# A change to a kernel

A Trainium2 kernel in Tile for eight cores. Each change is traced through the code before it is run; then its result is given, and at the end why.

## The reference

~~~python
import numpy as np
import jax
import jax.numpy as jnp
def _softmax(x, axis=-1):
    return jax.nn.softmax(x, axis=axis)
def _gelu(x):
    return jax.nn.gelu(x, approximate=True)
def _silu(x):
    return jax.nn.silu(x)
def _sigmoid(x):
    return jax.nn.sigmoid(x)
def _layernorm(x, axis=-1, eps=1e-05):
    m = jnp.mean(x, axis=axis, keepdims=True)
    v = jnp.var(x, axis=axis, keepdims=True)
    return (x - m) / jnp.sqrt(v + eps)
def _scatter_add(tgt, idx, src, axis=0):
    return tgt.at[idx].add(src)
def _segment_sum(src, seg, n):
    return jax.ops.segment_sum(src, seg, n)
kernel_name = 'mk_xattn_ffn_d1_seqx_r8_9e84fe'
def setup_float32(seed: int=0):
    np.random.seed(seed)
    _w = jnp.asarray
    def _rec_inputs():
        import jax
        import jax.numpy as jnp
        _rk = jax.random.key(0)
        x = -0.0003929 + 0.9999 * jax.random.normal(jax.random.fold_in(_rk, 1), (4, 256, 256), jnp.float32)
        _lenS = 256 - jax.random.randint(jax.random.fold_in(_rk, 7), (4,), 0, max(1, 256 // 4) + 1, jnp.int32)
        _lenS2 = 256 - jax.random.randint(jax.random.fold_in(_rk, 8), (4,), 0, max(1, 256 // 4) + 1, jnp.int32)
        _ctx_1024P = jax.random.normal(jax.random.fold_in(_rk, 11), (4, 16, 128), jnp.float32)
        _ctx_1024c = jax.random.dirichlet(jax.random.fold_in(_rk, 511), 0.3 * jnp.ones((16,), jnp.float32), (4, 256))
        _ctx_1024t = jnp.einsum('bsk,bkd->bsd', _ctx_1024c, _ctx_1024P)
        _ctx_1024t = _ctx_1024t * jax.lax.rsqrt(jnp.mean(jnp.square(_ctx_1024t)) + 1e-12) * 0.953939
        ctx_1024 = 0.000227908 + 0.99994 * (_ctx_1024t + 0.3 * jax.random.normal(jax.random.fold_in(_rk, 611), (4, 256, 128), jnp.float32))
        return (x, ctx_1024)
    x, ctx_1024 = _rec_inputs()
    def _L0_xattn_setup():
        import jax, jax.numpy as jnp
        import numpy as np
        EPS = 1e-05
        def rmsnorm(x, g, eps=EPS):
            var = jnp.mean(jnp.square(x), axis=-1, keepdims=True)
            return x * jax.lax.rsqrt(var + eps) * g
        key = jax.random.key(0)
        ks = jax.random.split(key, 8)
        B, Sq, Skv = (2, 512, 64)
        dim, cdim, H, D = (256, 128, 16, 128)
        inner = H * D
        s = lambda f: 1.0 / np.sqrt(f)
        return {'hidden_states': jax.random.normal(ks[0], (B, Sq, dim), jnp.float32), 'encoder_hidden_states': jax.random.normal(ks[1], (B, Skv, cdim), jnp.float32), 'Wq': jax.random.normal(ks[2], (dim, inner), jnp.float32) * s(dim), 'Wk': jax.random.normal(ks[3], (cdim, inner), jnp.float32) * s(cdim), 'Wv': jax.random.normal(ks[4], (cdim, inner), jnp.float32) * s(cdim), 'Wo': jax.random.normal(ks[5], (inner, dim), jnp.float32) * s(inner), 'gq': jnp.ones((D,), jnp.float32), 'gk': jnp.ones((D,), jnp.float32)}
    _L0_xattn_all = _L0_xattn_setup()
    _L0_xattn_in = {k: v for k, v in _L0_xattn_all.items() if k in ('Wq', 'Wk', 'Wv', 'Wo', 'gq', 'gk')}
    del _L0_xattn_all
    def _L0_ffn_setup():
        import jax, jax.numpy as jnp
        import numpy as np
        DIM = 256
        HIDDEN = 1024
        GROUP = 64
        def _ternary_weight(w, group_size):
            wb = w.astype(jnp.bfloat16)
            wg = wb.reshape(-1, group_size)
            scale = jnp.clip(jnp.mean(jnp.abs(wg), axis=-1, keepdims=True), 1e-08, None)
            q = jnp.clip(jnp.round(wg / scale), -1.0, 1.0)
            qs = (q * scale).reshape(w.shape).astype(w.dtype)
            return w + jax.lax.stop_gradient(qs - w)
        def _rms_norm(x):
            eps = jnp.asarray(jnp.finfo(x.dtype).eps, x.dtype)
            ms = jnp.mean(jnp.square(x), axis=-1, keepdims=True)
            return x * jax.lax.rsqrt(ms + eps)
        key = jax.random.key(0)
        k_x, k_fc, k_proj = jax.random.split(key, 3)
        x = jax.random.normal(k_x, (4, 512, DIM), dtype=jnp.float32)
        W_fc = jax.random.normal(k_fc, (HIDDEN, DIM), dtype=jnp.float32) / np.sqrt(DIM)
        W_proj = jax.random.normal(k_proj, (DIM, HIDDEN), dtype=jnp.float32) / np.sqrt(HIDDEN)
        return {'x': x, 'W_fc': W_fc, 'W_proj': W_proj}
    _L0_ffn_all = _L0_ffn_setup()
    _L0_ffn_in = {k: v for k, v in _L0_ffn_all.items() if k in ('W_fc', 'W_proj')}
    del _L0_ffn_all
    return {'x': x, 'ctx_1024': ctx_1024, 'L0_xattn_Wq': _L0_xattn_in['Wq'], 'L0_xattn_Wk': _L0_xattn_in['Wk'], 'L0_xattn_Wv': _L0_xattn_in['Wv'], 'L0_xattn_Wo': _L0_xattn_in['Wo'], 'L0_xattn_gq': _L0_xattn_in['gq'], 'L0_xattn_gk': _L0_xattn_in['gk'], 'L0_ffn_W_fc': _L0_ffn_in['W_fc'], 'L0_ffn_W_proj': _L0_ffn_in['W_proj']}
def reference_float32(x, ctx_1024, L0_xattn_Wq, L0_xattn_Wk, L0_xattn_Wv, L0_xattn_Wo, L0_xattn_gq, L0_xattn_gk, L0_ffn_W_fc, L0_ffn_W_proj):
    import jax
    import jax.numpy as jnp
    def _L0_xattn_ref(hidden_states, encoder_hidden_states, Wq, Wk, Wv, Wo, gq, gk):
        import jax, jax.numpy as jnp
        import numpy as np
        EPS = 1e-05
        def rmsnorm(x, g, eps=EPS):
            var = jnp.mean(jnp.square(x), axis=-1, keepdims=True)
            return x * jax.lax.rsqrt(var + eps) * g
        B, Sq, _ = hidden_states.shape
        Skv = encoder_hidden_states.shape[1]
        D = gq.shape[0]
        H = Wq.shape[1] // D
        scale = 1.0 / np.sqrt(D)
        q = (hidden_states @ Wq).reshape(B, Sq, H, D)
        k = (encoder_hidden_states @ Wk).reshape(B, Skv, H, D)
        v = (encoder_hidden_states @ Wv).reshape(B, Skv, H, D)
        q = rmsnorm(q, gq)
        k = rmsnorm(k, gk)
        scores = jnp.einsum('bqhd,bkhd->bhqk', q, k) * scale
        attn = jax.nn.softmax(scores, axis=-1)
        out = jnp.einsum('bhqk,bkhd->bqhd', attn, v)
        out = out.reshape(B, Sq, H * D)
        return out @ Wo
    def _L0_ffn_ref(x, W_fc, W_proj):
        import jax, jax.numpy as jnp
        import numpy as np
        DIM = 256
        HIDDEN = 1024
        GROUP = 64
        def _ternary_weight(w, group_size):
            wb = w.astype(jnp.bfloat16)
            wg = wb.reshape(-1, group_size)
            scale = jnp.clip(jnp.mean(jnp.abs(wg), axis=-1, keepdims=True), 1e-08, None)
            q = jnp.clip(jnp.round(wg / scale), -1.0, 1.0)
            qs = (q * scale).reshape(w.shape).astype(w.dtype)
            return w + jax.lax.stop_gradient(qs - w)
        def _rms_norm(x):
            eps = jnp.asarray(jnp.finfo(x.dtype).eps, x.dtype)
            ms = jnp.mean(jnp.square(x), axis=-1, keepdims=True)
            return x * jax.lax.rsqrt(ms + eps)
        w1 = _ternary_weight(W_fc, GROUP)
        h = jnp.einsum('bsd,hd->bsh', x, w1)
        h = jnp.square(jax.nn.relu(h))
        hn = _rms_norm(h)
        w2 = _ternary_weight(W_proj, GROUP)
        return jnp.einsum('bsh,dh->bsd', hn, w2)
    x = x + _L0_xattn_ref(_layernorm(x, axis=-1), ctx_1024, L0_xattn_Wq, L0_xattn_Wk, L0_xattn_Wv, L0_xattn_Wo, L0_xattn_gq, L0_xattn_gk)
    x = x + _L0_ffn_ref(_layernorm(x, axis=-1), L0_ffn_W_fc, L0_ffn_W_proj)
    return x
_drawn_inputs = setup_float32
def setup_float32(seed=0):
    import zlib
    import numpy as np
    out = dict(_drawn_inputs(seed))
    spreads = {'L0_xattn_gq': (1.0, 0.2), 'L0_xattn_gk': (1.0, 0.2)}
    factors = {}
    for name, (base, spread) in spreads.items():
        noise = np.random.default_rng([zlib.crc32(name.encode()), seed]).standard_normal(out[name].shape)
        drawn = base * np.exp(spread * noise) if base else spread * noise
        out[name] = jnp.asarray(drawn.astype(out[name].dtype))
    for name, factor in factors.items():
        out[name] = (out[name] * factor).astype(out[name].dtype)
    return out
def setup_inputs():
    return {k: jnp.asarray(v).astype(jnp.bfloat16) for k, v in setup_float32(0).items()}
def reference(**inputs):
    out = reference_float32(**{k: v.astype(jnp.float32) for k, v in inputs.items()})
    return jax.tree.map(lambda v: v.astype(jnp.bfloat16), out)
~~~

## The kernel

This version passes the check below.

~~~python
import numpy as np
import concourse.bass as bass
import concourse.tile as tile
from concourse import mybir
from concourse.libnrt import (
    PhysicalAddress,
    get_dma_mask_from_physical,
    logical_to_physical_core_id,
)
F32 = mybir.dt.float32
BF16 = mybir.dt.bfloat16
ACT = mybir.ActivationFunctionType
OP = mybir.AluOpType
AX = mybir.AxisListType
ET = mybir.EngineType
ALL = ("core_a", "core_b", "hbm")
BATCH = ("core_a", "core_b")
GROUP = [list(range(8))]
P = 128
def input_shard_spec():
    return {
        "x": (BATCH, None, None),
        "ctx_1024": (BATCH, None, None),
        "L0_xattn_Wq": (None, "hbm"),
        "L0_xattn_Wk": (None, "hbm"),
        "L0_xattn_Wv": (None, "hbm"),
        "L0_xattn_Wo": ("hbm", None),
        "L0_ffn_W_fc": (ALL, None),
        "L0_ffn_W_proj": (None, ALL),
    }
def _peer(arm, rank):
    lg = arm.logical - arm.logical % 8 + rank
    phys = logical_to_physical_core_id(lg, arm.node_id_4, trn_type="TRN2")
    pa = PhysicalAddress.from_phys(phys)
    return pa, get_dma_mask_from_physical(arm.pa.phys, phys)
def _weight_sends(arm, cc, wg):
    rank = arm.logical % 8
    taken, sends = 0, []
    for q in sorted((q for q in range(8) if q != rank), key=lambda q: (q // 4 == rank // 4)):
        pa, mask = _peer(arm, q)
        free = [e for e in range(16) if (mask & ~taken) >> e & 1][:2]
        engines = sum(1 << e for e in free)
        assert len(free) == 2
        taken |= engines
        sends.append(bass.RemoteDMATransfer(
            dma_engine_mask=engines, src=wg[:, 0, :],
            dst=bass.Dst(wg[:, rank ^ q, :], rid=pa.rid, pnc=pa.pnc, write_sem=cc.sems[0].sem)))
    return sends
def _inc_to_rank0(rank):
    return 0 if rank == 0 else 16 if rank < 4 else 8
def kernel(tc, ins, outs):
    nc = tc.nc
    x, ctx = ins["x"], ins["ctx_1024"]
    Wq, Wk, Wv, Wo = (ins["L0_xattn_" + k] for k in ("Wq", "Wk", "Wv", "Wo"))
    gq, gk = ins["L0_xattn_gq"], ins["L0_xattn_gk"]
    Wfc, Wproj = ins["L0_ffn_W_fc"], ins["L0_ffn_W_proj"]
    out = outs[0]
    V, S, T, G = nc.vector, nc.scalar, nc.tensor, nc.gpsimd
    from contextlib import ExitStack
    with ExitStack() as es:
        sb = es.enter_context(tc.sbuf_pool(name="sb", bufs=1))
        pp = es.enter_context(tc.psum_pool(name="pp", bufs=8))
        def bank(name, shape, dt=F32):
            return pp.tile(shape, dt, name=name, tag="b")
        def st(name, shape, dt=BF16):
            return sb.tile(shape, dt, name=name)
        x_sb = st("x_sb", [P, 2, 256])
        c_sb = st("c_sb", [P, 2, 128])
        wq_sb = st("wq_sb", [P, 2, 1024])
        wk_sb = st("wk_sb", [P, 1024])
        wv_sb = st("wv_sb", [P, 1024])
        wo_sb = st("wo_sb", [P, 8, 256])
        wf_sb = st("wf_sb", [P, 512])
        g_sb = st("g_sb", [P, 2])
        wg = st("wg", [P, 8, 512])
        wmine = st("wmine", [P, 512])
        recv = st("recv", [P, 256])
        part = st("part", [P, 256])
        gat = st("gat", [P, 8, 256])
        es.enter_context(tc.manual_schedule(
            engines={ET.PE, ET.Activation, ET.DVE, ET.Pool, ET.SP}))
        nc.sync.dma_start(out=c_sb[:], in_=ctx[0].rearrange("(c p) d -> p c d", p=P))
        S.dma_start(out=x_sb[:], in_=x[0].rearrange("(t p) d -> p t d", p=P))
        nc.sync.dma_start(out=wk_sb[:], in_=Wk[:, :])
        wqv = Wq.rearrange("(c p) n -> p c n", p=P)
        for g in range(2):
            nc.sync.dma_start(out=wq_sb[:, :, g * 512:(g + 1) * 512],
                              in_=wqv[:, :, g * 512:(g + 1) * 512])
        S.preload_act_table_set("natural_log_exp_and_others")
        ident = st("ident", [P, P])
        ones = st("ones", [P, P])
        selw = st("selw", [P, 240])
        back = st("back", [P, 8, P])
        epsk = st("epsk", [P, 1], F32)
        epsq = st("epsq", [P, 1], F32)
        G.memset(ones[:], 1.0)
        G.affine_select(out=ident[:], in_=ones[:], pattern=[[-1, P]], compare_op=OP.is_equal,
                        fill=0.0, base=0, channel_multiplier=1)
        G.dma_start(out=g_sb[:, 0:1], in_=gq.rearrange("(p o) -> p o", o=1))
        G.dma_start(out=g_sb[:, 1:2], in_=gk.rearrange("(p o) -> p o", o=1))
        nc.sync.dma_start(out=wf_sb[:, 0:256], in_=Wfc[:, :])
        nc.sync.dma_start(out=wf_sb[:, 256:512].rearrange("p (t h) -> p t h", t=2),
                          in_=Wproj.rearrange("(t p) h -> p t h", p=P))
        nc.sync.dma_start(out=wv_sb[:], in_=Wv[:, :])
        nc.sync.dma_start(out=wo_sb[:], in_=Wo.rearrange("(h p) n -> p h n", p=P))
        G.affine_select(out=back[:], in_=ones[:].unsqueeze(1).broadcast_to([P, 8, P]),
                        pattern=[[-16, 8], [0, P]], compare_op=OP.is_equal,
                        fill=0.0, base=0, channel_multiplier=1)
        v_sb = st("v_sb", [P, 2, 8, 129])
        G.memset(v_sb[:, :, :, 128:129], 1.0)
        warm = st("warm", [P, 512])
        V.memset(warm[:], 0.0)
        V.memset(selw[:], 0.0)
        V.memset(selw[:, 112:128], 1.0)
        V.memset(epsk[:], 1e-5)
        V.memset(epsq[:], 65536.0 * 128 * 1e-10)
        half = nc.vector.partition_id() % 2
        cT = st("cT", [P, 256])
        pw = bank("pw", [P, 512])
        def spin(n):
            for _ in range(n):
                T.matmul(pw[:], warm[:, 0:P], warm[:], start=True, stop=True)
        spin(5)
        ps = bank("ps_c", [P, 256], BF16)
        for c in range(2):
            T.transpose(ps[:, c * P:(c + 1) * P], c_sb[:, c, :], ident[:])
        V.tensor_copy(cT[:], ps[:])
        spin(2)
        xsum = st("xsum", [P, 2], F32)
        xj = st("xj", [P, 2, 256])
        xn = st("xn", [P, 2, 256])
        for t in range(2):
            S.activation(xj[:, t, :], x_sb[:, t, :], ACT.Copy, accum_out=xsum[:, t:t + 1])
        for t in range(2):
            slot = 1 - half if t == 0 else half
            V.tensor_scalar(xn[:, bass.ds(slot, 1), :], x_sb[:, t:t + 1, :], 256.0, xsum[:, t:t + 1],
                            OP.mult, OP.subtract)
        xT = st("xT", [P, 2, 2, P])
        sqx = st("sqx", [P, 2, 2, P])
        kraw = st("kraw", [P, 8, 256])
        sqk = st("sqk", [P, 8, 256])
        kT = st("kT", [P, 8, 256])
        pbs = st("pbs", [P, 8, 256])
        qraw = st("qraw", [P, 2, 8, P])
        sqq = st("sqq", [P, 2, 8, P])
        qT = st("qT", [P, 2, 8, P])
        gg = st("gg", [P, 1], F32)
        rk = st("rk", [P, 256], F32)
        rkb = st("rkb", [P, 256])
        rq = st("rq", [P, 2, P], F32)
        rqb = st("rqb", [P, 2, P])
        pT = st("pT", [P, 2, 8, 2, P])
        on = st("on", [P, 2, 8, P])
        oT = st("oT", [P, 2, 8, P])
        rc = st("rc", [P, 2, 8], F32)
        HG = [(0, 3), (3, 6), (6, 8)]
        tl = {}
        def sel(h):
            return selw[:, 112 - 16 * h:240 - 16 * h]
        def x_tr(t, evac=True):
            psx = tl["psx", t] = bank("psx", [P, 2, P], BF16)
            for c in range(2):
                T.transpose(psx[:, c, :], xn[:, t, c * P:(c + 1) * P], ident[:])
            if evac:
                x_ev(t)
        def x_ev(t):
            V.tensor_copy(xT[:, t], tl["psx", t][:])
        def x_sq(t):
            G.tensor_scalar(sqx[:, t], xT[:, t], 0.5e-5, None, OP.mult)
            G.tensor_tensor(sqx[:, t], sqx[:, t], xT[:, t], OP.mult)
        def k_mm(j):
            pk = tl["pk", j] = bank("pk", [P, 2, 256])
            for i in range(2):
                h = 2 * j + i
                T.matmul(pk[:, i, :], wk_sb[:, h * P:(h + 1) * P], cT[:], start=True, stop=True)
        def k_raw(j):
            hs = slice(2 * j, 2 * j + 2)
            S.copy(kraw[:, hs, :], tl["pk", j][:])
        def k_sq(j):
            hs = slice(2 * j, 2 * j + 2)
            V.tensor_tensor(sqk[:, hs, :], kraw[:, hs, :], kraw[:, hs, :], OP.mult)
        def k_sel(j):
            if j == 0:
                tl["psk2"] = bank("psk2", [P, 256])
            for h in (2 * j, 2 * j + 1):
                T.matmul(tl["psk2"][:], sel(h), sqk[:, h, :], start=h == 0, stop=h == 7)
        def k_rs():
            S.activation(rk[:], tl["psk2"][:], ACT.Ln, bias=epsk[:], scale=1.0 / 128)
            S.activation(rkb[:], rk[:], ACT.Exp, scale=-0.5)
        def k_back(j):
            pb = tl["pbk", j] = bank("pbk", [P, 2, 256])
            for i in range(2):
                T.matmul(pb[:, i, :], back[:, 2 * j + i, :], rkb[:], start=True, stop=True)
        def k_scale(j):
            hs = slice(2 * j, 2 * j + 2)
            V.scalar_tensor_tensor(kT[:, hs, :], tl["pbk", j][:], gg[:], kraw[:, hs, :],
                                   OP.mult, OP.mult)
        def k_pbs(j):
            hs = slice(2 * j, 2 * j + 2)
            S.activation(pbs[:, hs, :], tl["pbk", j][:], ACT.Copy, scale=gg[:])
        def k_scale_s(j):
            hs = slice(2 * j, 2 * j + 2)
            V.tensor_tensor(kT[:, hs, :], pbs[:, hs, :], kraw[:, hs, :], OP.mult)
        def q_mm(t, g):
            pq = tl["pq", t, g] = bank("pq", [P, 4, P])
            for j in range(4):
                h = 4 * g + j
                for c in range(2):
                    T.matmul(pq[:, j, :], wq_sb[:, c, h * P:(h + 1) * P], xT[:, t, c, :],
                             start=c == 0, stop=c == 1)
        def q_raw(t, g):
            S.copy(qraw[:, t, 4 * g:4 * g + 4, :], tl["pq", t, g][:])
        def q_sq(t, g, eng):
            gs = slice(4 * g, 4 * g + 4)
            eng.tensor_tensor(sqq[:, t, gs, :], qraw[:, t, gs, :], qraw[:, t, gs, :], OP.mult)
        def q_sel(t, g):
            if g == 0:
                tl["psq2", t] = bank("psq2", [P, P])
                for c in range(2):
                    T.matmul(tl["psq2", t][:], ones[:], sqx[:, t, c, :], start=c == 0, stop=False)
            for h in range(4 * g, 4 * g + 4):
                T.matmul(tl["psq2", t][:], sel(h), sqq[:, t, h, :], start=False, stop=h == 7)
        def q_rs(t):
            S.activation(rq[:, t], tl["psq2", t][:], ACT.Ln, bias=epsq[:])
            S.activation(rqb[:, t], rq[:, t], ACT.Exp, scale=-0.5)
        def q_back(t, g):
            pb = tl["pbq", t, g] = bank("pbq", [P, 4, P])
            for j in range(4):
                T.matmul(pb[:, j, :], back[:, 4 * g + j, :], rqb[:, t], start=True, stop=True)
        def q_scale(t, g):
            gs = slice(4 * g, 4 * g + 4)
            V.tensor_tensor(qT[:, t, gs, :], tl["pbq", t, g][:], qraw[:, t, gs, :], OP.mult)
        def v_mm(c, s):
            pv = tl["pv", c, s] = bank("pv", [P, 4, P])
            T.matmul(pv[:], cT[:, c * P:(c + 1) * P], wv_sb[:, s * 512:(s + 1) * 512],
                     start=True, stop=True)
        def v_ev(c, s, eng):
            dst = v_sb[:, c, 4 * s:4 * s + 4, 0:128]
            if eng is S:
                S.copy(dst, tl["pv", c, s][:])
            else:
                V.tensor_copy(dst, tl["pv", c, s][:])
        def s_mm(t, j):
            pS = tl["pS", t, j] = bank("pS", [P, 2, 2, P])
            for i in range(2):
                h = 2 * j + i
                for c in range(2):
                    T.matmul(pS[:, i, c, :], kT[:, h, c * P:(c + 1) * P], qT[:, t, h, :],
                             start=True, stop=True)
        def s_exp(t, j):
            S.activation(pT[:, t, 2 * j:2 * j + 2], tl["pS", t, j][:], ACT.Exp)
        pe = st("pe", [P, 256])
        nmx = st("nmx", [P, 1], F32)
        def flag():
            G.tensor_tensor(gab[:], g_sb[:, 0:1], g_sb[:, 1:2], OP.mult)
            G.tensor_tensor(gab[:], gab[:], gab[:], OP.mult)
            G.tensor_reduce(gmx[:], gab[:], AX.C, OP.max)
            G.tensor_scalar(gflag[:], gmx[:], 25.0, None, OP.is_gt)
        def true_max(t):
            for h in range(8):
                sn = bank("sn", [P, 256])
                T.matmul(sn[:], qT[:, t, h, :], kT[:, h, :], start=True, stop=True)
                V.tensor_reduce(nmx[:], sn[:], AX.X, OP.max)
                V.tensor_scalar(nmx[:], nmx[:], -1.0, None, OP.mult)
                S.activation(pe[:], sn[:], ACT.Exp, bias=nmx[:])
                pn = bank("pn", [P, 2, P], BF16)
                for c in range(2):
                    T.transpose(pn[:, c, :], pe[:, c * P:(c + 1) * P], ident[:])
                V.tensor_copy(pT[:, t, h], pn[:])
        def guard():
            with tc.If(unsafe != 0):
                true_max(0)
                true_max(1)
                for k in range(3):
                    av(0, k)
                    o_norm(0, k)
                    o_tr(0, k)
                    o_ev(0, k, V)
                    wo(0, k)
                S.copy(part[:], tl["po", 0][:])
        def av(t, k):
            a, b = HG[k]
            pa = tl["pa", t, k] = bank("pa", [P, b - a, 129])
            for h in range(a, b):
                for c in range(2):
                    T.matmul(pa[:, h - a, :], pT[:, t, h, c, :], v_sb[:, c, h, :],
                             start=c == 0, stop=c == 1)
        def o_norm(t, k):
            a, b = HG[k]
            pa = tl["pa", t, k]
            V.reciprocal(rc[:, t, a:b], pa[:, :, 128])
            V.tensor_tensor(on[:, t, a:b, :], pa[:, :, 0:128],
                            rc[:, t, a:b].unsqueeze(2).broadcast_to([P, b - a, P]), OP.mult)
        def o_tr(t, k):
            a, b = HG[k]
            pt = tl["pt", t, k] = bank("pt", [P, b - a, P], BF16)
            for h in range(a, b):
                T.transpose(pt[:, h - a, :], on[:, t, h, :], ident[:])
        def o_ev(t, k, eng):
            a, b = HG[k]
            if eng is S:
                S.copy(oT[:, t, a:b, :], tl["pt", t, k][:])
            else:
                V.tensor_copy(oT[:, t, a:b, :], tl["pt", t, k][:])
        def wo(t, k):
            if k == 0:
                tl["po", t] = bank("po", [P, 256])
            a, b = HG[k]
            for h in range(a, b):
                T.matmul(tl["po", t][:], oT[:, t, h, :], wo_sb[:, h, :], start=h == 0, stop=h == 7)
        w3 = wf_sb[:].rearrange("p (g e) -> p g e", e=64)
        sc = st("sc", [P, 8], F32)
        scb = st("scb", [P, 8])
        thr = st("thr", [P, 8], F32)
        wu = st("wu", [P, 2, 8, 64], F32)
        wp = st("wp", [P, 2, 8, 64])
        wn = st("wn", [P, 8, 64])
        wt = st("wt", [P, 8, 64])
        wtf = wt[:].rearrange("p g e -> p (g e)")
        bc8 = [P, 8, 64]
        def w_scale():
            V.tensor_reduce(sc[:], w3, AX.X, OP.add, apply_absolute_value=True)
        def w_quant():
            G.tensor_scalar(scb[:], sc[:], 1.0 / 64, 1e-8, OP.mult, OP.max)
            G.tensor_scalar(thr[:], scb[:], 0.501953125, None, OP.mult)
            G.tensor_tensor(wu[:, 0], w3, thr[:].unsqueeze(2).broadcast_to(bc8), OP.subtract)
            G.tensor_tensor(wu[:, 1], w3, thr[:].unsqueeze(2).broadcast_to(bc8), OP.add)
            G.tensor_scalar(wp[:, 0], wu[:, 0], 0.0, None, OP.is_gt)
            G.tensor_scalar(wp[:, 1], wu[:, 1], 0.0, None, OP.is_lt)
            G.tensor_tensor(wn[:], wp[:, 0], wp[:, 1], OP.subtract)
            G.tensor_tensor(wt[:], wn[:], scb[:].unsqueeze(2).broadcast_to(bc8), OP.mult)
        def w_tr():
            psw = tl["psw"] = bank("psw", [P, 512], BF16)
            for i in range(4):
                T.transpose(psw[:, i * P:(i + 1) * P], wtf[:, i * P:(i + 1) * P], ident[:])
        gab = st("gab", [P, 1], F32)
        gmx = st("gmx", [1, 1], F32)
        gflag = st("gflag", [1, 1], mybir.dt.int32)
        G.memset(gat[:], 0.0)
        cc = es.enter_context(tc.collective(
            replica_groups=GROUP, shared_outs=[wg[:], recv[:], gat[:]], sems=3))
        k_mm(0)
        k_mm(1)
        x_tr(0)
        x_sq(0)
        x_tr(1, False)
        k_mm(2)
        k_mm(3)
        k_raw(0)
        k_raw(1)
        k_sq(0)
        x_ev(1)
        x_sq(1)
        flag()
        q_mm(0, 0)
        q_mm(0, 1)
        V.tensor_tensor(gg[:], g_sb[:, 0:1], g_sb[:, 1:2], OP.mult)
        k_raw(2)
        k_sq(1)
        k_sel(0)
        k_raw(3)
        k_sq(2)
        k_sel(1)
        q_raw(0, 0)
        k_sq(3)
        k_sel(2)
        k_sel(3)
        q_raw(0, 1)
        k_rs()
        q_sq(0, 0, V)
        w_scale()
        w_quant()
        q_sq(0, 1, V)
        q_sel(0, 0)
        v_mm(0, 0)
        v_mm(1, 0)
        v_ev(0, 0, S)
        v_ev(1, 0, S)
        q_mm(1, 0)
        k_back(0)
        k_back(1)
        k_scale(0)
        k_pbs(1)
        q_sel(0, 1)
        q_rs(0)
        k_back(2)
        k_back(3)
        k_scale_s(1)
        k_scale(2)
        unsafe = nc.values_load(gflag[:], engines=[ET.PE, ET.Activation, ET.DVE],
                                min_val=0, max_val=1)
        q_mm(1, 1)
        q_back(0, 0)
        q_back(0, 1)
        q_scale(0, 0)
        k_pbs(3)
        q_raw(1, 0)
        q_raw(1, 1)
        s_mm(0, 0)
        s_exp(0, 0)
        s_mm(0, 1)
        s_exp(0, 1)
        k_scale_s(3)
        q_sq(1, 0, V)
        q_scale(0, 1)
        q_sel(1, 0)
        s_mm(0, 2)
        s_mm(0, 3)
        s_exp(0, 2)
        q_sq(1, 1, V)
        q_sel(1, 1)
        q_rs(1)
        s_exp(0, 3)
        v_mm(0, 1)
        v_mm(1, 1)
        v_ev(0, 1, S)
        v_ev(1, 1, S)
        av(0, 0)
        o_norm(0, 0)
        q_back(1, 0)
        q_back(1, 1)
        q_scale(1, 0)
        s_mm(1, 0)
        s_exp(1, 0)
        s_mm(1, 1)
        s_exp(1, 1)
        q_scale(1, 1)
        av(0, 1)
        o_norm(0, 1)
        av(0, 2)
        s_mm(1, 2)
        s_exp(1, 2)
        o_norm(0, 2)
        s_mm(1, 3)
        s_exp(1, 3)
        w_tr()
        o_tr(0, 0)
        o_ev(0, 0, V)
        o_tr(0, 1)
        o_ev(0, 1, V)
        S.copy(wmine[:], tl["psw"][:])
        o_tr(0, 2)
        o_ev(0, 2, V)
        wo(0, 0)
        wo(0, 1)
        wo(0, 2)
        S.copy(part[:], tl["po", 0][:])
        inc = cc.remote_dma_broadcast_einops(
            wg[:], wmine[:], remote_sem=cc.sems[0], repeat="R p f -> S p R f")
        guard()
        for arm in tc.SwitchCoreId([ET.Pool], n=256):
            pa_, mask = _peer(arm, (arm.logical % 8) ^ 1)
            cc.remote_dma(recv[:], part[:], remote_sem=cc.sems[1], pid=pa_.pnc,
                          routing_id=pa_.rid, dma_engine_mask=mask)
        cc.wait_inc(cc.sems[1], 16, acquire=[recv[:]])
        av(1, 0)
        o_norm(1, 0)
        av(1, 1)
        o_norm(1, 1)
        o_tr(1, 0)
        o_ev(1, 0, S)
        av(1, 2)
        o_norm(1, 2)
        o_tr(1, 1)
        o_ev(1, 1, S)
        wo(1, 0)
        o_tr(1, 2)
        o_ev(1, 2, V)
        wo(1, 1)
        wo(1, 2)
        xr = st("xr", [P, 1, 256], F32)
        V.tensor_tensor(xr[:], x_sb[:, bass.ds(half, 1), :], recv[:].unsqueeze(1), OP.add)
        po1 = tl["po", 1]
        xr = st("xr", [P, 1, 256], F32)
        V.tensor_tensor(xr[:], x_sb[:, bass.ds(half, 1), :], recv[:].unsqueeze(1), OP.add)
        x2 = st("x2", [P, 256], F32)
        x2s = st("x2s", [P, 1], F32)
        V.tensor_tensor_reduce(x2[:], po1[:], xr[:, 0, :], 1.0, 0.0, OP.add, OP.add, x2s[:])
        xn2 = st("xn2", [P, 256])
        xT2 = st("xT2", [P, 2, P])
        V.tensor_scalar(xn2[:], x2[:], 256.0, x2s[:], OP.mult, OP.subtract)
        psx2 = bank("psx2", [P, 2, P], BF16)
        for c in range(2):
            T.transpose(psx2[:, c, :], xn2[:, c * P:(c + 1) * P], ident[:])
        V.tensor_copy(xT2[:], psx2[:])
        cc.wait_inc(cc.sems[0], inc, acquire=[wg[:]])
        st2 = st("st2", [P, 6], F32)
        mv2 = st("mv2", [P, 2], F32)
        be = st("be", [P, 1], F32)
        rl = st("rl", [P, 8, P])
        h2 = st("h2", [P, 8, P])
        ph = [None] * 4
        def f1(k):
            ph[k] = bank("ph", [P, 2, P])
            for i in range(2):
                for c in range(2):
                    T.matmul(ph[k][:, i, :], wg[:, 2 * k + i, c * P:(c + 1) * P], xT2[:, c, :],
                             start=c == 0, stop=c == 1)
            ks = slice(2 * k, 2 * k + 2)
            S.activation(rl[:, ks, :], ph[k][:], ACT.Relu, scale=1.0 / 256)
            V.tensor_tensor(h2[:, ks, :], rl[:, ks, :], rl[:, ks, :], OP.mult)
        py = bank("py", [P, 256])
        pg = bank("pg", [P, P])
        def f2(k):
            for r in (2 * k, 2 * k + 1):
                T.matmul(py[:], h2[:, r, :], wg[:, r, 256:512], start=r == 0, stop=r == 7)
        def gram(k):
            for r in (2 * k, 2 * k + 1):
                T.matmul(pg[:], h2[:, r, :], h2[:, r, :], start=r == 0, stop=r == 7)
        f1(0)
        V.bn_stats(st2[:], x2[:])
        V.bn_aggr(mv2[:], st2[:])
        V.tensor_scalar(be[:], mv2[:, 1:2], 1e-5, None, OP.add)
        V.scalar_tensor_tensor(be[:], be[:], float(np.finfo(np.float32).eps), be[:],
                               OP.mult, OP.mult)
        f1(1)
        gram(0)
        f1(2)
        gram(1)
        f1(3)
        f2(0)
        gram(2)
        f2(1)
        gram(3)
        f2(2)
        f2(3)
        dg = st("dg", [P, P], F32)
        ss = st("ss", [P, 1], F32)
        rf = st("rf", [P, 1], F32)
        V.tensor_tensor_reduce(dg[:], pg[:], ident[:], 1.0, 0.0, OP.mult, OP.add, ss[:])
        S.activation(rf[:], ss[:], ACT.Ln, bias=be[:], scale=1.0 / 1024)
        S.activation(rf[:], rf[:], ACT.Exp, scale=-0.5)
        V.scalar_tensor_tensor(gat[:, 0, :], py[:], rf[:], x2[:], OP.mult, OP.add)
        for arm in tc.SwitchCoreId([ET.Pool], n=256):
            rank = arm.logical % 8
            if rank == 0:
                cc.wait_inc(cc.sems[2], sum(map(_inc_to_rank0, range(8))), acquire=[gat[:]])
            else:
                pa_, mask = _peer(arm, 0)
                assert bin(mask).count("1") == _inc_to_rank0(rank)
                cc.remote_dma(gat[:, rank, :], gat[:, 0, :], remote_sem=cc.sems[2], pid=pa_.pnc,
                              routing_id=pa_.rid, dma_engine_mask=mask)
        ov = out[:, :, :].flatten().rearrange("(r p d) -> p r d", p=P, d=256)
        nc.sync.dma_start(out=ov[:, 0:4, :], in_=gat[:, 0:4, :])
        S.dma_start(out=ov[:, 4:8, :], in_=gat[:, 4:8, :])
~~~

## The check

Each version is built for the chip and then run in the instruction-level simulator with its race detector on. The run must end, and the outputs must be finite and agree with the reference within bounds. A version can fail by a data race, a semaphore race, a deadlock, NaN or inf, wrong values, a read of memory that it has not written, or a refusal by the build. The simulator fills memory that was never written with NaN and refuses most reads of bytes that still belong to an earlier tile. Tile gives a tile its slot at its first write; tiles of one tag take their slots in the order in which the code first writes them, while other ready work may be reordered; a deadlock over slots is found when the kernel is built.

## Change 1, to the kernel above

~~~diff
--- before.py
+++ after.py
@@ -15,6 +15,7 @@
 ET = mybir.EngineType
 ALL = ("core_a", "core_b", "hbm")
 BATCH = ("core_a", "core_b")
+MAGIC = 1.5 * 2.0 ** 23
 GROUP = [list(range(8))]
 P = 128
 def input_shard_spec():
@@ -81,6 +82,8 @@
             engines={ET.PE, ET.Activation, ET.DVE, ET.Pool, ET.SP}))
         nc.sync.dma_start(out=c_sb[:], in_=ctx[0].rearrange("(c p) d -> p c d", p=P))
         S.dma_start(out=x_sb[:], in_=x[0].rearrange("(t p) d -> p t d", p=P))
+        S.dma_start(out=g_sb[:, 0:1], in_=gq.rearrange("(p o) -> p o", o=1))
+        S.dma_start(out=g_sb[:, 1:2], in_=gk.rearrange("(p o) -> p o", o=1))
         nc.sync.dma_start(out=wk_sb[:], in_=Wk[:, :])
         wqv = Wq.rearrange("(c p) n -> p c n", p=P)
         for g in range(2):
@@ -96,8 +99,6 @@
         G.memset(ones[:], 1.0)
         G.affine_select(out=ident[:], in_=ones[:], pattern=[[-1, P]], compare_op=OP.is_equal,
                         fill=0.0, base=0, channel_multiplier=1)
-        G.dma_start(out=g_sb[:, 0:1], in_=gq.rearrange("(p o) -> p o", o=1))
-        G.dma_start(out=g_sb[:, 1:2], in_=gk.rearrange("(p o) -> p o", o=1))
         nc.sync.dma_start(out=wf_sb[:, 0:256], in_=Wfc[:, :])
         nc.sync.dma_start(out=wf_sb[:, 256:512].rearrange("p (t h) -> p t h", t=2),
                           in_=Wproj.rearrange("(t p) h -> p t h", p=P))
@@ -114,6 +115,7 @@
         V.memset(selw[:, 112:128], 1.0)
         V.memset(epsk[:], 1e-5)
         V.memset(epsq[:], 65536.0 * 128 * 1e-10)
+        V.memset(gat[:], 0.0)
         half = nc.vector.partition_id() % 2
         cT = st("cT", [P, 256])
         pw = bank("pw", [P, 512])
@@ -216,10 +218,11 @@
         def q_sel(t, g):
             if g == 0:
                 tl["psq2", t] = bank("psq2", [P, P])
+            for h in range(4 * g, 4 * g + 4):
+                T.matmul(tl["psq2", t][:], sel(h), sqq[:, t, h, :], start=h == 0, stop=False)
+            if g == 1:
                 for c in range(2):
-                    T.matmul(tl["psq2", t][:], ones[:], sqx[:, t, c, :], start=c == 0, stop=False)
-            for h in range(4 * g, 4 * g + 4):
-                T.matmul(tl["psq2", t][:], sel(h), sqq[:, t, h, :], start=False, stop=h == 7)
+                    T.matmul(tl["psq2", t][:], ones[:], sqx[:, t, c, :], start=False, stop=c == 1)
         def q_rs(t):
             S.activation(rq[:, t], tl["psq2", t][:], ACT.Ln, bias=epsq[:])
             S.activation(rqb[:, t], rq[:, t], ACT.Exp, scale=-0.5)
@@ -267,17 +270,12 @@
                 for c in range(2):
                     T.transpose(pn[:, c, :], pe[:, c * P:(c + 1) * P], ident[:])
                 V.tensor_copy(pT[:, t, h], pn[:])
-        def guard():
+        def guard(redo):
             with tc.If(unsafe != 0):
                 true_max(0)
                 true_max(1)
-                for k in range(3):
-                    av(0, k)
-                    o_norm(0, k)
-                    o_tr(0, k)
-                    o_ev(0, k, V)
-                    wo(0, k)
-                S.copy(part[:], tl["po", 0][:])
+                for step in redo:
+                    step()
         def av(t, k):
             a, b = HG[k]
             pa = tl["pa", t, k] = bank("pa", [P, b - a, 129])
@@ -303,40 +301,45 @@
             else:
                 V.tensor_copy(oT[:, t, a:b, :], tl["pt", t, k][:])
         def wo(t, k):
-            if k == 0:
+            if k == 0 and t == 0:
                 tl["po", t] = bank("po", [P, 256])
             a, b = HG[k]
             for h in range(a, b):
-                T.matmul(tl["po", t][:], oT[:, t, h, :], wo_sb[:, h, :], start=h == 0, stop=h == 7)
+                T.matmul(tl["po", t][:], oT[:, t, h, :], wo_sb[:, h, :],
+                         start=t == 0 and h == 0, stop=h == 7)
         w3 = wf_sb[:].rearrange("p (g e) -> p g e", e=64)
         sc = st("sc", [P, 8], F32)
         scb = st("scb", [P, 8])
-        thr = st("thr", [P, 8], F32)
-        wu = st("wu", [P, 2, 8, 64], F32)
-        wp = st("wp", [P, 2, 8, 64])
-        wn = st("wn", [P, 8, 64])
+        rsc = st("rsc", [P, 8], F32)
+        wr = st("wr", [P, 8, 64])
         wt = st("wt", [P, 8, 64])
         wtf = wt[:].rearrange("p g e -> p (g e)")
         bc8 = [P, 8, 64]
         def w_scale():
             V.tensor_reduce(sc[:], w3, AX.X, OP.add, apply_absolute_value=True)
-        def w_quant():
-            G.tensor_scalar(scb[:], sc[:], 1.0 / 64, 1e-8, OP.mult, OP.max)
-            G.tensor_scalar(thr[:], scb[:], 0.501953125, None, OP.mult)
-            G.tensor_tensor(wu[:, 0], w3, thr[:].unsqueeze(2).broadcast_to(bc8), OP.subtract)
-            G.tensor_tensor(wu[:, 1], w3, thr[:].unsqueeze(2).broadcast_to(bc8), OP.add)
-            G.tensor_scalar(wp[:, 0], wu[:, 0], 0.0, None, OP.is_gt)
-            G.tensor_scalar(wp[:, 1], wu[:, 1], 0.0, None, OP.is_lt)
-            G.tensor_tensor(wn[:], wp[:, 0], wp[:, 1], OP.subtract)
-            G.tensor_tensor(wt[:], wn[:], scb[:].unsqueeze(2).broadcast_to(bc8), OP.mult)
+            V.tensor_scalar(scb[:], sc[:], 1.0 / 64, 1e-8, OP.mult, OP.max)
+            V.reciprocal(rsc[:], scb[:])
+        def w_ratio():
+            G.tensor_tensor(wr[:], w3, rsc[:].unsqueeze(2).broadcast_to(bc8), OP.mult)
+        def w_round():
+            V.tensor_scalar(wr[:], wr[:], MAGIC, MAGIC, OP.add, OP.subtract)
+            V.tensor_scalar(wr[:], wr[:], 1.0, -1.0, OP.min, OP.max)
+        def w_mul():
+            G.tensor_tensor(wt[:], wr[:], scb[:].unsqueeze(2).broadcast_to(bc8), OP.mult)
         def w_tr():
             psw = tl["psw"] = bank("psw", [P, 512], BF16)
             for i in range(4):
                 T.transpose(psw[:, i * P:(i + 1) * P], wtf[:, i * P:(i + 1) * P], ident[:])
+        xo = st("xo", [P, 256])
+        def x_own():
+            V.tensor_copy(xo[:].unsqueeze(1), x_sb[:, bass.ds(half, 1), :])
+        def wo_x():
+            tl["po", 1] = bank("po", [P, 256])
+            T.matmul(tl["po", 1][:], ident[:], xo[:], start=True, stop=False)
         gab = st("gab", [P, 1], F32)
         gmx = st("gmx", [1, 1], F32)
         gflag = st("gflag", [1, 1], mybir.dt.int32)
-        G.memset(gat[:], 0.0)
+        flag()
         cc = es.enter_context(tc.collective(
             replica_groups=GROUP, shared_outs=[wg[:], recv[:], gat[:]], sems=3))
         k_mm(0)
@@ -351,7 +354,6 @@
         k_sq(0)
         x_ev(1)
         x_sq(1)
-        flag()
         q_mm(0, 0)
         q_mm(0, 1)
         V.tensor_tensor(gg[:], g_sb[:, 0:1], g_sb[:, 1:2], OP.mult)
@@ -361,98 +363,113 @@
         k_raw(3)
         k_sq(2)
         k_sel(1)
+        unsafe = nc.values_load(gflag[:], engines=[ET.PE, ET.Activation, ET.DVE],
+                                min_val=0, max_val=1)
         q_raw(0, 0)
         k_sq(3)
         k_sel(2)
         k_sel(3)
         q_raw(0, 1)
         k_rs()
+        w_scale()
+        w_ratio()
         q_sq(0, 0, V)
-        w_scale()
-        w_quant()
         q_sq(0, 1, V)
         q_sel(0, 0)
+        q_sel(0, 1)
+        q_rs(0)
+        q_mm(1, 0)
+        k_back(0)
+        k_back(1)
+        q_back(0, 0)
+        k_scale(0)
+        k_pbs(1)
+        q_scale(0, 0)
+        k_back(2)
+        q_back(0, 1)
+        k_back(3)
+        s_mm(0, 0)
+        k_pbs(2)
+        q_raw(1, 0)
+        k_scale_s(1)
+        q_scale(0, 1)
+        w_round()
+        w_mul()
+        q_mm(1, 1)
+        s_exp(0, 0)
+        s_mm(0, 1)
+        k_pbs(3)
+        k_scale_s(2)
+        q_raw(1, 1)
+        q_sq(1, 0, V)
+        k_scale_s(3)
+        s_exp(0, 1)
+        s_mm(0, 2)
+        s_mm(0, 3)
+        q_sq(1, 1, V)
+        q_sel(1, 0)
+        q_sel(1, 1)
+        s_exp(0, 2)
+        q_rs(1)
+        s_exp(0, 3)
         v_mm(0, 0)
         v_mm(1, 0)
         v_ev(0, 0, S)
         v_ev(1, 0, S)
-        q_mm(1, 0)
-        k_back(0)
-        k_back(1)
-        k_scale(0)
-        k_pbs(1)
-        q_sel(0, 1)
-        q_rs(0)
-        k_back(2)
-        k_back(3)
-        k_scale_s(1)
-        k_scale(2)
-        unsafe = nc.values_load(gflag[:], engines=[ET.PE, ET.Activation, ET.DVE],
-                                min_val=0, max_val=1)
-        q_mm(1, 1)
-        q_back(0, 0)
-        q_back(0, 1)
-        q_scale(0, 0)
-        k_pbs(3)
-        q_raw(1, 0)
-        q_raw(1, 1)
-        s_mm(0, 0)
-        s_exp(0, 0)
-        s_mm(0, 1)
-        s_exp(0, 1)
-        k_scale_s(3)
-        q_sq(1, 0, V)
-        q_scale(0, 1)
-        q_sel(1, 0)
-        s_mm(0, 2)
-        s_mm(0, 3)
-        s_exp(0, 2)
-        q_sq(1, 1, V)
-        q_sel(1, 1)
-        q_rs(1)
-        s_exp(0, 3)
+        q_back(1, 0)
+        q_back(1, 1)
+        av(0, 0)
         v_mm(0, 1)
         v_mm(1, 1)
         v_ev(0, 1, S)
         v_ev(1, 1, S)
-        av(0, 0)
-        o_norm(0, 0)
-        q_back(1, 0)
-        q_back(1, 1)
         q_scale(1, 0)
         s_mm(1, 0)
+        o_norm(0, 0)
+        q_scale(1, 1)
         s_exp(1, 0)
         s_mm(1, 1)
         s_exp(1, 1)
-        q_scale(1, 1)
         av(0, 1)
-        o_norm(0, 1)
         av(0, 2)
         s_mm(1, 2)
         s_exp(1, 2)
-        o_norm(0, 2)
         s_mm(1, 3)
         s_exp(1, 3)
+        o_norm(0, 1)
+        o_norm(0, 2)
+        x_own()
         w_tr()
+        S.copy(wmine[:], tl["psw"][:])
+        inc = cc.remote_dma_broadcast_einops(
+            wg[:], wmine[:], remote_sem=cc.sems[0], repeat="R p f -> S p R f")
+        def redo_av(k):
+            def f():
+                av(0, k)
+                o_norm(0, k)
+            return f
+        def redo_tr(k):
+            def f():
+                o_tr(0, k)
+                o_ev(0, k, V)
+            return f
+        guard([redo_av(0), redo_av(1), redo_av(2)])
         o_tr(0, 0)
         o_ev(0, 0, V)
         o_tr(0, 1)
         o_ev(0, 1, V)
-        S.copy(wmine[:], tl["psw"][:])
         o_tr(0, 2)
-        o_ev(0, 2, V)
+        o_ev(0, 2, S)
         wo(0, 0)
         wo(0, 1)
         wo(0, 2)
         S.copy(part[:], tl["po", 0][:])
-        inc = cc.remote_dma_broadcast_einops(
-            wg[:], wmine[:], remote_sem=cc.sems[0], repeat="R p f -> S p R f")
-        guard()
         for arm in tc.SwitchCoreId([ET.Pool], n=256):
             pa_, mask = _peer(arm, (arm.logical % 8) ^ 1)
             cc.remote_dma(recv[:], part[:], remote_sem=cc.sems[1], pid=pa_.pnc,
                           routing_id=pa_.rid, dma_engine_mask=mask)
         cc.wait_inc(cc.sems[1], 16, acquire=[recv[:]])
+        wo_x()
         av(1, 0)
         o_norm(1, 0)
         av(1, 1)
@@ -468,25 +485,21 @@
         o_ev(1, 2, V)
         wo(1, 1)
         wo(1, 2)
-        xr = st("xr", [P, 1, 256], F32)
-        V.tensor_tensor(xr[:], x_sb[:, bass.ds(half, 1), :], recv[:].unsqueeze(1), OP.add)
-        po1 = tl["po", 1]
-        xr = st("xr", [P, 1, 256], F32)
-        V.tensor_tensor(xr[:], x_sb[:, bass.ds(half, 1), :], recv[:].unsqueeze(1), OP.add)
         x2 = st("x2", [P, 256], F32)
         x2s = st("x2s", [P, 1], F32)
-        V.tensor_tensor_reduce(x2[:], po1[:], xr[:, 0, :], 1.0, 0.0, OP.add, OP.add, x2s[:])
+        V.tensor_tensor_reduce(x2[:], tl["po", 1][:], recv[:], 1.0, 0.0, OP.add, OP.add, x2s[:])
         xn2 = st("xn2", [P, 256])
         xT2 = st("xT2", [P, 2, P])
+        st2 = st("st2", [P, 6], F32)
+        mv2 = st("mv2", [P, 2], F32)
+        be = st("be", [P, 1], F32)
         V.tensor_scalar(xn2[:], x2[:], 256.0, x2s[:], OP.mult, OP.subtract)
         psx2 = bank("psx2", [P, 2, P], BF16)
         for c in range(2):
             T.transpose(psx2[:, c, :], xn2[:, c * P:(c + 1) * P], ident[:])
+        V.bn_stats(st2[:], x2[:])
         V.tensor_copy(xT2[:], psx2[:])
         cc.wait_inc(cc.sems[0], inc, acquire=[wg[:]])
-        st2 = st("st2", [P, 6], F32)
-        mv2 = st("mv2", [P, 2], F32)
-        be = st("be", [P, 1], F32)
         rl = st("rl", [P, 8, P])
         h2 = st("h2", [P, 8, P])
         ph = [None] * 4
@@ -496,31 +509,42 @@
                 for c in range(2):
                     T.matmul(ph[k][:, i, :], wg[:, 2 * k + i, c * P:(c + 1) * P], xT2[:, c, :],
                              start=c == 0, stop=c == 1)
+        def relu(k):
             ks = slice(2 * k, 2 * k + 2)
             S.activation(rl[:, ks, :], ph[k][:], ACT.Relu, scale=1.0 / 256)
+        def relu_sq(k):
+            ks = slice(2 * k, 2 * k + 2)
             V.tensor_tensor(h2[:, ks, :], rl[:, ks, :], rl[:, ks, :], OP.mult)
-        py = bank("py", [P, 256])
-        pg = bank("pg", [P, P])
+        def relu_v(k):
+            ks = slice(2 * k, 2 * k + 2)
+            V.tensor_scalar(rl[:, ks, :], ph[k][:], 1.0 / 256, 0.0, OP.mult, OP.max)
         def f2(k):
             for r in (2 * k, 2 * k + 1):
                 T.matmul(py[:], h2[:, r, :], wg[:, r, 256:512], start=r == 0, stop=r == 7)
         def gram(k):
             for r in (2 * k, 2 * k + 1):
                 T.matmul(pg[:], h2[:, r, :], h2[:, r, :], start=r == 0, stop=r == 7)
-        f1(0)
-        V.bn_stats(st2[:], x2[:])
+        for k in range(4):
+            f1(k)
+        py = bank("py", [P, 256])
+        pg = bank("pg", [P, P])
+        relu(0)
+        relu_v(1)
+        relu_sq(0)
+        relu_sq(1)
+        relu(2)
+        relu_sq(2)
+        relu(3)
+        relu_sq(3)
         V.bn_aggr(mv2[:], st2[:])
         V.tensor_scalar(be[:], mv2[:, 1:2], 1e-5, None, OP.add)
         V.scalar_tensor_tensor(be[:], be[:], float(np.finfo(np.float32).eps), be[:],
                                OP.mult, OP.mult)
-        f1(1)
         gram(0)
-        f1(2)
+        f2(0)
         gram(1)
-        f1(3)
-        f2(0)
+        f2(1)
         gram(2)
-        f2(1)
         gram(3)
         f2(2)
         f2(3)
~~~

### Trace

**Step 1, the hunks in order.**
1. `MAGIC = 1.5 * 2.0 ** 23` is added.
2. The two `g_sb` loads move from the Pool queue to the Activation queue.
3. `V.memset(gat[:], 0.0)` replaces the Pool memset; `gat` is in `shared_outs`.
4. `q_sel` starts `psq2` with the head selections and adds `sqx` last.
5. `guard(redo)` takes steps; `po` and `part` leave the If.
6. `wo` opens `po` only for t=0; `wo_x` opens `po` for t=1 with `ident` and `xo`.
7. Quantisation becomes `w_scale`, `w_ratio`, `w_round`, `w_mul` over `rsc`, `wr`, `scb`.
8. `x_own` fills `xo` [128, 256]; `xr` goes.
9. `flag()` and `values_load` move earlier; the attention order is rebuilt over tag "b", 8 slots.
10. The broadcast stays before the guard; `part` and `recv` follow it.
11. The residual reads `tl["po", 1]` and `recv`; `bn_stats` moves up.
12. The FFN issues four `f1`, then relus, then gram and f2.

**Step 2, names and first writers.** `flag()` uses `gab`, `gmx` and `gflag`, which are declared on the three lines above its call. It reads both columns of `g_sb`, written by the two `S.dma_start` calls; Tile supplies the semaphore. `thr`, `wu`, `wp`, `wn` and `po1` have no remaining use. `rsc` and `scb` are written in `w_scale`, called before `w_ratio`. `py` and `pg` are assigned before the first `gram(0)`. `redo_tr` is defined and not called. No name lacks a writer.

**Step 3, `psq2`.** For `q_sel(t, 0)`, h=0 has start=True and `sel(0)` is `selw[:, 112:240]`, 128 columns, so the first matmul covers all 128 partitions and 128 columns of the output. h=1..3 add. For `q_sel(t, 1)`, h=4..7 add, then `ones` with `sqx` c=0 and c=1, with stop at c=1. Could another start clear these bits midway? The Trainium skill's PSUM page says that `first_mm` clears a whole bank over the written quadrants, and no other live tile shares the bank. The sum has the same terms as before, and `q_rs` is called after both halves.

**Step 4, the open group in `po` for t=1.** `wo_x` writes `[P, 256]` with start=True, `ident` as stationary operand, so the product is `xo`. Then `wo(1, 0)` h=0 has `start=t == 0 and h == 0`, False; h=7 stops. Transposes into `pt` fall between these matmuls, and the same page says that a 2-byte transpose clears its bank's bits; `pt` is another tile in another bank. Is `xo` the right half? With half=0, `xn[1]` takes `x_sb[0]`; with half=1, `xn[1]` takes `x_sb[1]`. Tile row t=1 is therefore x[half], which `x_own` copies. Then `x2 = po1 + recv`, one PSUM and one SBUF input, which VectorE may take. For t=0, `wo(0, 0)` allocates and starts its own bank.

**Step 5, the ternary weights.** `wr` is BF16, so `w * rsc` is rounded to bf16, as the reference's bf16 division is. The add and subtract of 12582912 are two operations of one instruction, and the skill gives VectorE fp32 internals, so the intermediate is not cut to bf16. At ratio 0.5 the result is 0, half to even, as `jnp.round`; 0.50390625 becomes 1; 2.7 becomes 3 and is clipped to 1. Can reciprocal and multiply land on another bf16 than division? The decisive midpoint is 257/512; a quotient of two 8-bit significands cannot equal it, and its nearest distance is about 2^-17 relative, far above fp32 error. `wr * scb` is exact for ±1 and 0. The values agree.

**Step 6, slots up to the first scores.** First writes on PE: pw, ps_c, pk0, pk1, psx0, psx1, pk2, pk3, pq00, pq01, psk2, psq2. pw ends with spin(2); ps_c and psx0/1 leave by VectorE copies; pk0..3 leave by `k_raw`. Their readers need no later PE instruction. Then come pq10, pbk0, pbk1, pbq00, pbk2, pbq01, pbk3, pS00: eight tiles, with psq2 of t=0 released by `q_rs(0)`, which needs only the earlier `q_sel(0, 1)`. pq11 is a ninth: pbk0 leaves by `k_scale(0)`, pbq00 by `q_scale(0, 0)`, pbk1 by `k_pbs(1)`, all of which precede in their queues anything tied to pq11.

**Step 7, cross-engine order after that.** ScalarE runs k_pbs(1), k_pbs(2), q_raw(1,0), s_exp(0,0), k_pbs(3), q_raw(1,1). `s_exp(0, 0)` needs `s_mm(0, 0)`, which needs `k_scale(0)` and `q_scale(0, 0)` on VectorE; these need `k_back(0)` and `q_back(0, 0)`, earlier on PE. `s_mm(0, 1)` needs heads 2 and 3, from `k_scale_s(1)` and `q_scale(0, 0)`. VectorE's `w_round` waits for `w_ratio` on Pool, which waits for `w_scale`, earlier on VectorE. `s_mm(0, 2)` and `(0, 3)` need `k_scale_s(2)`, `k_scale_s(3)` and `q_scale(0, 1)`; VectorE's `q_sq(1, 0)` between them needs only `q_raw(1, 0)`. No loop appears.

**Step 8, the second half's slots.** psq2 for t=1, pv00, pv10, pbq10, pbq11, pa00, pv01, pv11, then pS10. psq2 leaves by `q_rs(1)`, the pv tiles by ScalarE copies, pbq10 by `q_scale(1, 0)`, pa00 by `o_norm(0, 0)`. `av(0, 1)` reads heads 3 to 5, with v_sb from both `s` groups evacuated before. At `psw` the live set is at most pS10..13, pa01, pa02 and psw, seven, all with ready readers. The next tiles are within the guard, where no outer bank has to survive: po0 is now opened after it. In `true_max`, each sn and pn has its readers in the same trip.

**Step 9, the guard.** If taken, pT, rc and `on` for t=0 are rewritten before `o_tr(0, 0)`; for t=1, pT is rewritten before `av(1, 0)`. The pa tiles created inside are read only inside. PE, Activation and DVE load `unsafe`; no Pool instruction is inside. The earlier `values_load` waits for `flag()`, whose Pool instructions depend on `g_sb` alone.

**Step 10, `gat` across cores.** The memset is now on VectorE before the collective. Could a peer's row reach rank 0 before the zeros? A peer sends only after its `cc.wait_inc(cc.sems[0], inc, ...)`, which includes rank 0's weights; those come from wmine, w_tr, w_mul and `w_round`, later on rank 0's VectorE than the memset. The way the collective orders `shared_outs` is not printed, but this chain of waits closes the case. On every rank, `gat[:, 0, :]` is written later on the same engine.

**Step 11, exchange and FFN.** `wmine` is copied before its broadcast, `part` before its remote DMA; Pool's order of sends and waits is unchanged. psx2, ph0..3, pg and py make seven banks. `gram(0)` needs h2 rows 0 and 1, from relu(0) through `relu_sq(0)`; `relu_v(1)` fills rows 2 and 3 of `rl`, and `relu_sq(1)` those of h2. `relu_v` is one PSUM input scaled by 1/256 and floored at 0, same as Relu with that scale. `bn_aggr` follows `bn_stats`, and `be` precedes its use in Ln.

**Step 12, weighing.** No step reached a fault. The riskiest new access is the read of `po` for t=1, closed by `start=t == 0 and h == 0` together with `start=True, stop=False` in `wo_x`. What remains is builder behaviour around the earlier register load and the memset on another engine. The forecast is a pass.

Verdict before the run: it passes the check (chance of passing: 84 in 100).

### Result

The version passed the check.

## Why change 1 passed

A near version gave wrong values:

~~~text
AssertionError: relative error 1.292048e+02 > 2e-2
assert 129.20480238948312 < 0.02
~~~

From that version to this one:

~~~diff
--- before.py
+++ after.py
@@ -512,5 +512,5 @@
         def relu(k):
             ks = slice(2 * k, 2 * k + 2)
-            S.activation(rl[:, ks, :], ph[k][:], ACT.Relu)
+            S.activation(rl[:, ks, :], ph[k][:], ACT.Relu, scale=1.0 / 256)
         def relu_sq(k):
             ks = slice(2 * k, 2 * k + 2)
@@ -518,5 +518,5 @@
         def relu_v(k):
             ks = slice(2 * k, 2 * k + 2)
-            V.tensor_scalar(rl[:, ks, :], ph[k][:], 0.0, None, OP.max)
+            V.tensor_scalar(rl[:, ks, :], ph[k][:], 1.0 / 256, 0.0, OP.mult, OP.max)
         def f2(k):
             for r in (2 * k, 2 * k + 1):
@@ -539,5 +539,5 @@
         V.bn_aggr(mv2[:], st2[:])
         V.tensor_scalar(be[:], mv2[:, 1:2], 1e-5, None, OP.add)
-        V.scalar_tensor_tensor(be[:], be[:], float(np.finfo(np.float32).eps) / 65536.0, be[:],
+        V.scalar_tensor_tensor(be[:], be[:], float(np.finfo(np.float32).eps), be[:],
                                OP.mult, OP.mult)
         gram(0)
@@ -553,5 +553,5 @@
         rf = st("rf", [P, 1], F32)
         V.tensor_tensor_reduce(dg[:], pg[:], ident[:], 1.0, 0.0, OP.mult, OP.add, ss[:])
-        S.activation(rf[:], ss[:], ACT.Ln, bias=be[:], scale=1.0 / (1024 * 65536.0))
+        S.activation(rf[:], ss[:], ACT.Ln, bias=be[:], scale=1.0 / 1024)
         S.activation(rf[:], rf[:], ACT.Exp, scale=-0.5)
         V.scalar_tensor_tensor(gat[:, 0, :], py[:], rf[:], x2[:], OP.mult, OP.add)
~~~

The place where this could most easily have broken is the FFN's scale. `V.tensor_scalar(xn2[:], x2[:], 256.0, x2s[:], OP.mult, OP.subtract)` makes `xn2` 256 times the centred value, so each `ph` carries 256. In this version both relu paths take it out: `ACT.Relu, scale=1.0 / 256` in `relu`, and `1.0 / 256, 0.0, OP.mult, OP.max` in the new `relu_v`. So `h2` is the plain square, and `rf` is the inverse root of mean(h²) plus `be`, which `py` needs.

The near version kept the 256 in both paths. Its `h2` is 65536 times too large, `py` likewise, and `ss` 65536² times. Its Ln scale `1.0 / (1024 * 65536.0)` divides by 65536 only once, so `rf` is 1/256 of the true one rather than 1/65536. The FFN term then comes out 256 times too large; the eps constant is too small to matter.

An excess of 255 FFN terms with relative error 129.2048 would need an FFN term about 0.507 of the reference, which is plausible; the check's norm is not printed, so that match is likely, not shown. The deciding rule is arithmetic in the code: numerator and root must carry the same power of 256.

On a chip. No chip run of this version is shown, and a pass in the simulator leaves that open.

The trace in hindsight. Step 11 decided the FFN's new second relu path, whose scale change 1 keeps at 1/256: `relu_v` gives "same as Relu with that scale". It did not follow the power of 256 into `rf`.

Step 5 is false in "nearest distance is about 2^-17 relative": the gap is at least 1/(512·255), about 2^-17 absolute, which is about 2^-16 relative to 257/512. The conclusion stands.

Step 10 says a peer sends "only after its cc.wait_inc"; that call executes nothing by default. The send is late because `gat[:, 0, :]` depends on `wg` through `f1` and `f2`. Step 11's "Pool's order of sends and waits" likewise lists waits that Pool does not execute.

The result settles, for the simulator, step 12's doubts about the earlier register load and the memset on another engine.

To carry over. When a change adds a second path for a scaled activation or moves a scale factor, follow its power through the square, the sum of squares and the inverse root, and check that it cancels against the numerator.
